# A change to a kernel

A Trainium2 kernel in raw Bass. Each change is traced through the code before it is run; then its result is given, and at the end why.

## The inputs

From the reference program:

~~~python
kernel_name = 'mk_xattn_seq_d4_seqx_r8_95a095'
~~~

The reference program's inputs, by name, type and shape:

~~~text
x: float32 [8, 128, 256]
ctx_2048: float32 [8, 128, 256]
mask_BxS2_bf1: bool [8, 128]
mask_BxS2_ik0: int32 [8, 128]
mask_1x1xSxS2_fc1: float32 [1, 1, 128, 128]
mask_Bx1xSxS2_ff1: float32 [8, 1, 128, 128]
L0_xattn_ln1_w: float32 [256]
L0_xattn_ln1_b: float32 [256]
L0_xattn_q_w: float32 [256, 256]
L0_xattn_q_b: float32 [256]
L0_xattn_k_w: float32 [256, 256]
L0_xattn_k_b: float32 [256]
L0_xattn_v_w: float32 [256, 256]
L0_xattn_v_b: float32 [256]
L0_xattn_cproj_w: float32 [256, 256]
L0_xattn_cproj_b: float32 [256]
L0_xattn_ln2_w: float32 [256]
L0_xattn_ln2_b: float32 [256]
L0_xattn_fc_w: float32 [256, 1024]
L0_xattn_fc_b: float32 [1024]
L0_xattn_proj_w: float32 [1024, 256]
L0_xattn_proj_b: float32 [256]
L1_xattn_q_w: float32 [256, 256]
L1_xattn_q_b: float32 [256]
L1_xattn_kv_w: float32 [256, 512]
L1_xattn_kv_b: float32 [512]
L1_xattn_out_w: float32 [256, 256]
L1_xattn_out_b: float32 [256]
L1_xattn_postnorm_w: float32 [256]
L1_xattn_mlp_w1: float32 [256, 1024]
L1_xattn_mlp_b1: float32 [1024]
L1_xattn_mlp_w2: float32 [1024, 256]
L1_xattn_mlp_b2: float32 [256]
L2_xattn_ln1_scale: float32 [256]
L2_xattn_ln1_offset: float32 [256]
L2_xattn_wq1: float32 [256, 2048]
L2_xattn_bq1: float32 [2048]
L2_xattn_wk1: float32 [256, 2048]
L2_xattn_bk1: float32 [2048]
L2_xattn_wv1: float32 [256, 2048]
L2_xattn_bv1: float32 [2048]
L2_xattn_wo1: float32 [2048, 256]
L2_xattn_bo1: float32 [256]
L2_xattn_bias_k1: float32 [1, 1, 16, 128]
L2_xattn_bias_v1: float32 [1, 1, 16, 128]
L2_xattn_ln2_scale: float32 [256]
L2_xattn_ln2_offset: float32 [256]
L2_xattn_wq2: float32 [256, 2048]
L2_xattn_bq2: float32 [2048]
L2_xattn_wk2: float32 [256, 2048]
L2_xattn_bk2: float32 [2048]
L2_xattn_wv2: float32 [256, 2048]
L2_xattn_bv2: float32 [2048]
L2_xattn_wo2: float32 [2048, 256]
L2_xattn_bo2: float32 [256]
L2_xattn_bias_k2: float32 [1, 1, 16, 128]
L2_xattn_bias_v2: float32 [1, 1, 16, 128]
L2_xattn_ln_mlp_scale: float32 [256]
L2_xattn_ln_mlp_offset: float32 [256]
L2_xattn_w_fc1: float32 [256, 1024]
L2_xattn_b_fc1: float32 [1024]
L2_xattn_w_fc2: float32 [1024, 256]
L2_xattn_b_fc2: float32 [256]
L3_xattn_ln1_s: float32 [256]
L3_xattn_ln1_b: float32 [256]
L3_xattn_w_qkv: float32 [256, 768]
L3_xattn_b_qkv: float32 [768]
L3_xattn_w_ao: float32 [256, 256]
L3_xattn_b_ao: float32 [256]
L3_xattn_ln2_s: float32 [256]
L3_xattn_ln2_b: float32 [256]
L3_xattn_w_q: float32 [256, 256]
L3_xattn_b_q: float32 [256]
L3_xattn_w_kv: float32 [256, 512]
L3_xattn_b_kv: float32 [512]
L3_xattn_w_co: float32 [256, 256]
L3_xattn_b_co: float32 [256]
L3_xattn_ln3_s: float32 [256]
L3_xattn_ln3_b: float32 [256]
L3_xattn_w1: float32 [256, 1024]
L3_xattn_b1: float32 [1024]
L3_xattn_w2: float32 [1024, 256]
L3_xattn_b2: float32 [256]
~~~

## The kernel

This version passes the check below. Parts that the changes do not touch are left out, as marked.

~~~python
import numpy as np
import concourse.bass as bass
from concourse import mybir
from concourse.alu_op_type import AluOpType as ALU
from contextlib import ExitStack, contextmanager
F32 = mybir.dt.float32
F32R = mybir.dt.float32r
ACT = mybir.ActivationFunctionType
AX = mybir.AxisListType
P = 128
B, S, D = 8, 128, 256
H, HD = 16, 16
HK = 128
F = 1024
G = 4
NG = B // G
NS = 2
SB = G // NS
T = SB * S
C = D // P
FC = F // P
HC = P // HD
BANK = 512
BIG = 3.4028234663852886e38
COLS = [("L0_ln1_w", 2), ("L0_ln1_b", 2), ("L0_q_b", 2), ("L0_k_b", 2), ("L0_v_b", 2), ("L0_ln2_w", 2),
# ... lines 26 to 32 left out
NCOL = sum(n for _, n in COLS)
ROWS = ["L0_cproj_b", "L0_proj_b", "L1_out_b", "L1_mlp_b2", "L2_bo1", "L2_bo2", "L2_b_fc2", "L3_b_ao", "L3_b_co",
        "L3_b2"]
WEIGHTS_A = [("L0_q_w", D, D), ("L0_k_w", D, D), ("L0_v_w", D, D), ("L0_cproj_w", D, D), ("L0_fc_w", D, F), ("L0_proj_w", F, D),
             ("L1_q_w", D, D), ("L1_k_w", D, D), ("L1_v_w", D, D), ("L1_out_w", D, D), ("L1_mlp_w1", D, F), ("L1_mlp_w2", F, D)]
WEIGHTS_C = [("L2_w_fc1", D, F), ("L2_w_fc2", F, D), ("L3_w_qkv", D, 3 * D), ("L3_w_ao", D, D), ("L3_w_q", D, D),
             ("L3_w_kv", D, 2 * D), ("L3_w_co", D, D), ("L3_w1", D, F), ("L3_w2", F, D)]
WEIGHT_COLS = sum(k // P * n for _, k, n in WEIGHTS_A)
assert WEIGHT_COLS == sum(k // P * n for _, k, n in WEIGHTS_C)
class Counter:
    def __init__(self, sem, base):
        self.sem, self.base, self.here = sem, base, 0
class Program:
    def __init__(self, nc, ctx, plan):
        self.nc, self.ctx, self.plan, self.found = nc, ctx, plan, {"seed": {}, "events": set()}
        self.engines = {"PE": nc.tensor, "ACT": nc.scalar, "DVE": nc.vector, "POOL": nc.gpsimd, "SP": nc.sync}
        self.counters, self.idle = {}, {}
        self.said = {}
        self.reached = {}
        self.turn, self.step = None, {}
        for name in ["PE", "ACT", "DVE", "POOL"] + list(plan.get("seed", {})):
            self.counter(name)
    def counter(self, name):
        if name not in self.counters:
            sem = self.ctx.enter_context(self.nc.semaphore(f"s_{name}"))
            seed = self.plan.get("seed", {}).get(name, 0)
            if seed:
                self.nc.sync.sem_inc(sem, seed)
            self.counters[name] = Counter(sem, seed)
        return self.counters[name]
    def say(self, name, instr, *events):
        c = self.counter(name)
        by = 1 if name in self.engines else 16
        instr.then_inc(c.sem, by)
        c.here += by
        for event in events:
            self.said[event] = (name, c.here, 0)
            self.found["events"].add(event)
        return instr
    def wait(self, engine, *events):
        most = {}
        for event in events:
            if event not in self.said:
                assert self.turn is None or event not in self.plan.get("events", ()), event
                continue
            name, value, back = self.said[event]
            value -= back * self.step.get(name, 0)
            most[name] = max(most.get(name, value), value)
        for name, value in most.items():
            if self.reached.get((engine, name), value - 1) >= value:
                continue
            self.reached[engine, name] = value
            c = self.counters[name]
            at = c.base + value
            if self.turn is not None and self.step.get(name, 0):
                at = self.turn * self.step[name] + at
            self.engines[engine].wait_ge(c.sem, at)
            if engine == "SP":
                self.wait_ahead(engine)
    def wait_ahead(self, engine):
        if self.turn is None:
            return
        if engine not in self.idle:
            self.idle[engine] = self.ctx.enter_context(self.nc.semaphore(f"idle_{engine}"))
        self.engines[engine].sem_inc(self.idle[engine], 1)
    def everyone(self, but=()):
        for name, c in self.counters.items():
            if name in but or not c.here:
                continue
# ... lines 102 to 104 left out
        keep = {n for n in self.counters if n in but}
        self.said = {e: (n, v + 0, b) for e, (n, v, b) in self.said.items() if n in keep}
        for n, c in self.counters.items():
            if n not in keep:
                c.base, c.here = c.base + c.here, 0
        self.reached = {}
    @contextmanager
    def loop(self, name, turns, but=()):
        self.everyone(but)
        plan = self.plan.get(name, {"step": {}, "said": {}})
        self.step = plan["step"]
        for event, (n, v) in plan["said"].items():
            self.said[event] = (n, v, 1)
        with self.nc.Fori(0, turns) as turn:
            self.turn = turn
            yield turn
        step = {n: c.here for n, c in self.counters.items() if c.here and n not in but}
        assert not self.plan or plan["step"] == step, (name, plan["step"], step)
        self.found[name] = {"step": step, "said": {e: (n, v) for e, (n, v, b) in self.said.items() if not b and n not in but}}
        for n, v in step.items():
            self.found["seed"][n] = max(self.found["seed"].get(n, 0), v)
            self.counters[n].base += (turns - 1) * v
        self.turn, self.step, self.reached = None, {}, {}
        self.said = {e: (n, v, 0) for e, (n, v, b) in self.said.items() if not b}
def staged(n, stages, at=None):
    for t in range(n + max(lag for lag, _ in stages)):
        if at and t in at:
            at[t]()
        for lag, stage in stages:
            if 0 <= t - lag < n:
                stage(t - lag)
def build(nc, ins, out, plan):
    with ExitStack() as ctx:
        p = Program(nc, ctx, plan)
        say, wait = p.say, p.wait
        pe, act, dve, pool, sp = nc.tensor, nc.scalar, nc.vector, nc.gpsimd, nc.sync
        def sb(name, shape, where=ctx, dtype=F32):
            return where.enter_context(nc.sbuf_tensor(name, shape, dtype))
        psum = ctx.enter_context(nc.psum_tensor("psum", [P, 8, BANK], F32))
        def bank(k):
            return psum[:, k, :]
# ... lines 146 to 154 left out
        hT_all = sb("hT_all", [P, C, B * S])
        col, at = {}, 0
        for name, n in COLS:
            col[name] = cols[:, at:at + n]
            at += n
        def row(name):
            return rows[:, ROWS.index(name), :]
        for k in range(2):
            n = min(P, NCOL - k * P)
            say("dma_setup", sp.dma_start(col_rows[0:n, k, :], ins["cols"][k * P:k * P + n, :]), "cols loaded")
        w = {}
        def place_weights(table):
            at = 0
            for name, k, n in table:
                w[name] = weights[:, at:at + k // P * n].rearrange("p (c n) -> p c n", n=n)
                at += k // P * n
        pool.memset(half[:, :], -0.5)
        say("POOL", pool.memset(ident[:, :], 0.0), "ident cleared")
        say("POOL", pool.memset(of_head[:, :], 1.0), "of_head filled")
        wait("POOL", "ident cleared")
        say("POOL", pool.affine_select(out=ident[:, :], in_=ident[:, :], compare_op=ALU.not_equal, fill=1.0,
                                       base=0, pattern=[[-1, P]], channel_multiplier=1), "ident made")
        wait("POOL", "of_head filled")
        say("POOL", pool.affine_select(out=of_head[:, :], in_=of_head[:, :], compare_op=ALU.is_ge, fill=0.0, base=0,
                                       pattern=[[-HD, HC]], channel_multiplier=1), "of_head cut below")
        wait("POOL", "of_head cut below")
        say("POOL", pool.affine_select(out=of_head[:, :], in_=of_head[:, :], compare_op=ALU.is_ge, fill=0.0, base=HD - 1,
                                       pattern=[[HD, HC]], channel_multiplier=-1), "of_head made")
        wait("PE", "ident made")
        wait("PE", "cols loaded")
        for k in range(2):
            n = min(P, NCOL - k * P)
            say("PE", pe.transpose(bank(1)[:, k * P:k * P + n], col_rows[0:n, k, :], ident[0:n, 0:n]), "cols turned")
        wait("DVE", "cols turned")
        say("DVE", dve.tensor_copy(cols[:, :], bank(1)[:, 0:NCOL]), "cols made", "bank 1 drained")
        wait("DVE", "cols made")
        scale16 = float(1.0 / np.sqrt(np.float32(HD)))
        scaleK = float(1.0 / np.sqrt(np.float32(HK)))
        scale_of = {"L0_q_b": scale16, "L1_q_b": 1.0 / HD, "L3_b_q": scale16, "L2_bq1": scaleK, "L2_bq2": scaleK}
        for name, scale in scale_of.items():
            dve.tensor_scalar(col[name], col[name], scale, None, ALU.mult)
        dve.tensor_scalar(col["L3_b_qkv"][:, 0:C], col["L3_b_qkv"][:, 0:C], scale16, None, ALU.mult)
        for j in "12":
            say("DVE", dve.tensor_tensor(col["L2_bk" + j], col["L2_bk" + j], col["L2_bias_k" + j], ALU.subtract), "cols made")
        lin = {"bank": 0, "engine": 0}
        def next_bank(of):
            lin["bank"] += 1
            return of[lin["bank"] % len(of)]
        def next_engine():
            lin["engine"] += 1
            return ("ACT", "DVE")[lin["engine"] % 2]
        ALL = tuple(range(8))
        UPPER = (4, 5, 6, 7)
        LOWER = (0, 1, 2, 3)
        def affine(e, dst, src, scale, bias, *events):
            if e == "ACT":
                i = act.activation(dst, src, ACT.Identity, bias=0.0 if bias is None else bias,
                                   scale=1.0 if scale is None else scale)
            elif bias is None:
                i = dve.tensor_scalar(dst, src, 1.0 if scale is None else scale, None, ALU.mult)
            elif scale is None:
                i = dve.tensor_scalar(dst, src, bias, None, ALU.add)
            else:
                i = dve.tensor_scalar(dst, src, scale, bias, ALU.mult, ALU.add)
            say(e, i, *events)
        def norm(tag, x, batches, xn, st, rms=False):
            eps = 1e-6 if rms else 1e-5
            lo, hi = batches[0], batches[-1] + 1
            mean = st["mv"][:, lo:hi, 0]
            var = st["mv"][:, lo:hi, 1]
            wait("DVE", tag + "x ready")
            for b in batches:
                say("DVE", dve.bn_stats(st["bn"][:, 6 * b:6 * b + 6], x[:, b, :]), tag + "stats")
            wait("DVE", tag + "stats", tag + "ve read")
            p.wait_ahead("DVE")
            for b in batches:
                say("DVE", dve.bn_aggr(st["mv"][:, b, :], st["bn"][:, 6 * b:6 * b + 6]), tag + "moments")
            wait("DVE", tag + "moments")
            if rms:
                say("DVE", dve.tensor_tensor(st["ve"][:, lo:hi], mean, mean, ALU.mult), tag + "mean squared")
                wait("DVE", tag + "mean squared")
                say("DVE", dve.scalar_tensor_tensor(out=st["ve"][:, lo:hi], in0=st["ve"][:, lo:hi], scalar=eps, in1=var,
                                                    op0=ALU.add, op1=ALU.add), tag + "ve")
            else:
                say("DVE", dve.tensor_scalar(st["ve"][:, lo:hi], var, eps, None, ALU.add), tag + "ve")
            wait("POOL", tag + "ve")
            say("POOL", pool.tensor_tensor(st["rstd"][:, lo:hi], st["ve"][:, lo:hi], half[:, 0:hi - lo], ALU.pow),
                tag + "rstd", tag + "ve read")
            wait("DVE", tag + "rstd", tag + "xn turned")
            for b in batches:
                if rms:
                    i = dve.tensor_scalar(xn[:, b, :], x[:, b, :], st["rstd"][:, b:b + 1], None, ALU.mult)
                else:
                    i = dve.tensor_scalar(xn[:, b, :], x[:, b, :], st["mv"][:, b, 0:1], st["rstd"][:, b:b + 1],
                                          ALU.subtract, ALU.mult)
                say("DVE", i, tag + "xn ready", tag + "x normed")
        def to_features(src, ready, turned, dst, dst_ready, dst_free, scale=None, bias=None, banks=ALL, engine=None):
            k = next_bank(banks)
            wait("PE", ready, f"bank {k} drained")
            for c in range(C):
                for b in range(SB):
                    i = pe.transpose(bank(k)[:, (c * SB + b) * P:(c * SB + b + 1) * P], src[:, b, c * P:(c + 1) * P], ident[:, :])
            say("PE", i, f"bank {k} filled", turned)
            e = engine or next_engine()
            wait(e, f"bank {k} filled", *dst_free)
            for c in range(C):
                affine(e, dst[:, c, :], bank(k)[:, c * T:(c + 1) * T], None if scale is None else scale[:, c:c + 1],
                       None if bias is None else bias[:, c:c + 1], dst_ready, f"bank {k} drained")
        def linear_features(wt, src, ready, used, outs, drain, banks=ALL):
            for m in outs[::2]:
                k = next_bank(banks)
                wait("PE", ready, f"bank {k} drained")
                for n in range(2):
                    for c in range(C):
                        i = pe.matmul(bank(k)[:, n * T:(n + 1) * T], wt[:, c, (m + n) * P:(m + n + 1) * P], src[:, c, :],
                                      start=c == 0, stop=c == C - 1)
                say("PE", i, f"bank {k} filled", used)
                drain(m, k)
        def linear_tokens(wt, src, ready, used, banks=ALL):
            k = next_bank(banks)
            wait("PE", ready, f"bank {k} drained")
            for b in range(SB):
                for c in range(C):
                    i = pe.matmul(bank(k)[:, b * D:(b + 1) * D], src[:, c, b * P:(b + 1) * P], wt[:, c, :],
                                  start=c == 0, stop=c == C - 1)
            say("PE", i, f"bank {k} filled", used)
            return k
        class Stream:
            def __init__(self, t, where, n_src):
                def b(name, shape):
                    return sb(t + name, shape, where)
# ... lines 286 to 297 left out
            def fetch(self, turn, k):
                t = self.t
                wait("ACT", t + "x stored", t + "x copied", t + "x normed", t + "x turned", t + "cT used")
                p.wait_ahead("ACT")
                say("ACT", act.copy(self.x[:, :, :], x_all[:, bass.ds(turn * G + k * SB, SB), :]), t + "x ready")
                say("ACT", act.copy(self.cT[:, :, :], ctxT_all[:, :, bass.ds(turn * G * S + k * T, T)]), t + "cT ready")
            def norm(self, x=None, batches=range(SB), rms=False):
                norm(self.t, self.x if x is None else x, list(batches), self.xn, self.st, rms)
            def normed_features(self, scale, bias, banks=ALL):
                t = self.t
                to_features(self.xn, t + "xn ready", t + "xn turned", self.hT, t + "hT ready", [t + "hT used"], scale, bias, banks)
            def residual(self, name):
                t = self.t
                wait("POOL", t + "x ready", t + "xb used", t + "x normed")
                say("POOL", pool.tensor_tensor(self.xb[:, :, :], self.x[:, :, :],
                                               row(name).unsqueeze(1).to_broadcast([P, SB, D]), ALU.add), t + "xb ready", t + "x copied")
            def queries(self, wt, bias, scale, banks=ALL):
                t = self.t
                def drain(m, k):
                    wait("DVE", f"bank {k} filled", t + "qT spread 0", t + "qT spread 1")
                    for n in range(2):
                        affine("DVE", self.qT[:, n, :], bank(k)[:, n * T:(n + 1) * T], scale, bias[:, n:n + 1],
                               t + "qT ready", f"bank {k} drained")
                    self.spread()
                linear_features(wt, self.hT, t + "hT ready", t + "hT used", range(C), drain, banks)
            def spread(self):
                t = self.t
                wait("DVE", t + "qT ready", t + "qm used", t + "aT used")
                for j in range(HC):
                    affine("DVE", self.qm[:, 0, j, :], self.qT[:, 0, :], of_head[:, j:j + 1], None, t + "qm 0 ready", t + "qT spread 0")
                wait("POOL", t + "qT ready", t + "qm used")
                say("POOL", pool.tensor_tensor(self.qm[:, 1, :, :], self.qT[:, 1:2, :].to_broadcast([P, HC, T]),
                                               of_head[:, :].unsqueeze(2).to_broadcast([P, HC, T]), ALU.mult),
                    t + "qm 1 ready", t + "qT spread 1")
            def keys(self, wt, bias, src, ready, used, s, banks=ALL):
                t = self.t
                def drain(m, k):
                    wait("ACT", f"bank {k} filled", t + "kT used")
                    for n in range(2):
                        affine("ACT", self.kT[:, n, s, :], bank(k)[:, n * T:(n + 1) * T], None, bias[:, n:n + 1], t + f"kT {s} ready",
                               f"bank {k} drained")
                linear_features(wt, src, ready, used, range(C), drain, banks)
            def values(self, wt, src, ready, used, s, banks=ALL):
                t = self.t
                k = linear_tokens(wt, src, ready, used, banks)
                wait("ACT", f"bank {k} filled", t + "vaug used")
                affine("ACT", self.vaug[:, s, :, :, 0:HD].rearrange("p b h d -> p (b h) d"),
                       bank(k).rearrange("p (g d) -> p g d", d=HD), None, None, t + "vaug ready", f"bank {k} drained")
            def mlp_up(self, w1, b1, func, outs=range(FC), banks=ALL):
                t = self.t
                def drain(m, k):
                    wait("ACT", f"bank {k} filled", t + "aT used", t + "qm used")
                    for n in range(2):
                        say("ACT", act.activation(self.aT[:, m + n, :], bank(k)[:, n * T:(n + 1) * T], func,
                                                  bias=b1[:, m + n:m + n + 1]), t + "aT ready", f"bank {k} drained")
                linear_features(w1, self.hT, t + "hT ready", t + "hT used", outs, drain, banks)
            def mlp_down(self, w2):
                t = self.t
                k = next_bank(ALL)
                wait("PE", t + "aT ready", f"bank {k} drained")
                for b in range(SB):
                    for c in range(FC):
                        i = pe.matmul(bank(k)[:, b * D:(b + 1) * D], self.aT[:, c, b * P:(b + 1) * P], w2[:, c, :],
                                      start=c == 0, stop=c == FC - 1)
                say("PE", i, f"bank {k} filled", t + "aT used")
                wait("DVE", f"bank {k} filled", t + "xb ready", t + "x copied", t + "x turned", t + "x stored")
                say("DVE", dve.tensor_tensor(self.x[:, :, :], bank(k).rearrange("p (b d) -> p b d", b=SB), self.xb[:, :, :],
                                             ALU.add), t + "x ready", t + "xb used", f"bank {k} drained")
        def attention(streams, sh, n_src, mask_stage, v_bias, w_out, into_xb, after, at):
            per = 8 // n_src
            nk = n_src * S
            n_batch = H // per
            units = [(s, b, k * per // HC, k * per % HC, k % 2) for s in streams for b in range(SB) for k in range(n_batch)]
            def drained(r):
                return f"bank {2 * r} drained", f"bank {2 * r + 1} drained"
            def scores(u):
                s, b, c, h0, r = units[u]
                wait("PE", s.t + f"qm {c} ready", *(s.t + f"kT {n} ready" for n in range(n_src)), *drained(r))
                both = psum[:, 2 * r:2 * r + 2, :].rearrange("p g k -> p (g k)")
                for n in range(per):
                    i = pe.matmul(both[:, n * nk:(n + 1) * nk], s.qm[:, c, h0 + n, b * S:(b + 1) * S],
                                  s.kT[:, c, 0:n_src, b * S:(b + 1) * S], start=True, stop=True)
                say("PE", i, f"banks {r} scored", s.t + "qm used", s.t + "kT used")
# ... lines 381 to 396 left out
            def turn(u):
                v = u % len(sh["tiles"])
                for n in range(2):
                    wait("PE", f"tile {v} exp", f"bank {4 + n} drained")
                    for q in range(4):
                        i = pe.transpose(bank(4 + n)[:, q * P:(q + 1) * P], sh["tiles"][v][:, (4 * n + q) * P:(4 * n + q + 1) * P], ident[:, :])
                    say("PE", i, f"bank {4 + n} filled", f"tile {v} turned")
                    wait("ACT", f"bank {4 + n} filled", f"PT {u % 2} used")
                    say("ACT", act.copy(sh["PT"][:, u % 2, n, :], bank(4 + n)), f"PT {u % 2} {n} ready", f"bank {4 + n} drained")
            def weigh(u):
                s, b, c, h0, _ = units[u]
                if u % n_batch == 0:
                    wait("PE", "bank 6 drained")
                for n in range(per):
                    h = HC * c + h0 + n
                    for src in range(n_src):
                        q = n * n_src + src
                        wait("PE", f"PT {u % 2} {q // 4} ready", s.t + "vaug ready")
                        i = pe.matmul(bank(6)[:, h * 17:(h + 1) * 17], sh["PT"][:, u % 2, q // 4, (q % 4) * P:(q % 4 + 1) * P],
                                      s.vaug[:, src, b, h, :], start=src == 0, stop=src == n_src - 1)
                say("PE", i, "bank 6 filled", f"PT {u % 2} used", s.t + "vaug used")
            def last(stage):
                return lambda u: stage(*units[u][0:2]) if u % n_batch == n_batch - 1 else None
            def divide(s, b):
                t = s.t
                ov = bank(6)[:, 0:H * 17].rearrange("p (h d) -> p h d", d=17)
                wait("DVE", "bank 6 filled", t + "on turned")
                say("DVE", dve.reciprocal(s.rec[:, :].unsqueeze(2), ov[:, :, 16:17]), t + "rec")
                wait("DVE", t + "rec")
                say("DVE", dve.tensor_tensor(s.on[:, :].rearrange("p (h d) -> p h d", d=HD), ov[:, :, 0:HD],
                                             s.rec[:, :].unsqueeze(2).to_broadcast([P, H, HD]), ALU.mult), t + "on ready", "bank 6 drained")
            def features(s, b):
                t = s.t
                wait("PE", t + "on ready", "bank 7 drained")
                for c in range(C):
                    i = pe.transpose(bank(7)[:, c * P:(c + 1) * P], s.on[:, c * P:(c + 1) * P], ident[:, :])
                say("PE", i, "bank 7 filled", t + "on turned")
                wait("DVE", "bank 7 filled", t + f"OT {b} used")
                for c in range(C):
                    affine("DVE", s.OT[:, b, c, :], bank(7)[:, c * P:(c + 1) * P], None, v_bias[:, c:c + 1], t + f"OT {b} ready", "bank 7 drained")
            def project(s, b):
                t = s.t
                wait("PE", t + f"OT {b} ready", "bank 7 drained")
                for c in range(C):
                    i = pe.matmul(bank(7)[:, 0:D], s.OT[:, b, c, :], w_out[:, c, :], start=c == 0, stop=c == C - 1)
                say("PE", i, "bank 7 filled", t + f"OT {b} used")
                wait("DVE", "bank 7 filled", t + "xb ready", *([] if into_xb else [t + "x copied", t + "x turned"]))
                say("DVE", dve.tensor_tensor((s.xb if into_xb else s.x)[:, b, :], bank(7)[:, 0:D], s.xb[:, b, :], ALU.add),
                    t + "x ready", t + "xb used", "bank 7 drained")
                after(s, b)
            staged(len(units), [(2, turn), (0, scores), (0, softmax), (3, weigh), (3, last(divide)), (4, last(features)),
                                (5, last(project))], at)
        def shared_buffers(where, t):
            return {"tiles": [sb(f"{t}tile{k}", [P, 2 * BANK], where) for k in range(3)],
                    "PT": sb(t + "PT", [P, 2, 2, BANK], where), "max": sb(t + "max", [P, 2, 8], where)}
        def block(streams, sh, project_in, n_src, mask_stage, v_bias, w_out, row_out, into_xb, rms, meanwhile, started=False):
            for s in streams[1:] if started else streams:
                s.residual(row_out)
            if not started:
                project_in(streams[0], ALL)
            n_units = NS * SB * 2 * n_src
            at = {2: lambda: project_in(streams[1], UPPER)}
            at.update({n_units + (2 if n_src == 1 else 0) + k: f for k, f in enumerate(meanwhile)})
            attention(streams, sh, n_src, mask_stage, v_bias, w_out, into_xb,
                      lambda s, b: s.norm(s.xb if into_xb else s.x, [b], rms), at)
        class MLP:
            def __init__(self, streams, scale_bias, w1, b1, func, w2, row_out, after=lambda s: None, loaded=()):
                self.streams, self.scale_bias, self.up, self.w2 = streams, scale_bias, (w1, b1, func), w2
                self.row_out, self.after, self.loaded = row_out, after, loaded
            def begin(self, banks=LOWER):
                wait("PE", *self.loaded)
                first = self.streams[0]
                first.residual(self.row_out)
                first.normed_features(*self.scale_bias, banks)
            def meanwhile(self):
                first = self.streams[0]
                return [self.begin] + [lambda outs=outs: first.mlp_up(*self.up, outs, LOWER) for outs in (range(FC // 2), range(FC // 2, FC))]
            def rest(self):
                first, second = self.streams
                second.residual(self.row_out)
                second.normed_features(*self.scale_bias)
                first.mlp_down(self.w2)
                self.after(first)
                second.mlp_up(*self.up)
                second.mlp_down(self.w2)
                self.after(second)
            def all(self):
                self.begin(ALL)
                self.streams[0].mlp_up(*self.up)
                self.rest()
        raw = {f"{n}{k}": sb(f"raw {n}{k}", [P, C, HK]) for n in "qk" for k in range(2)}
        raw["v"], raw["o"] = sb("raw v", [P, C, 2 * HK]), sb("raw o", [P, 2, D])
        def load_qk_weights(j, k, head):
            for n in "qk":
                wait("SP", f"w{n}{k} cut")
                say(f"dma_w{n}{k}", sp.dma_start(raw[f"{n}{k}"][:, :, :], ins[f"w{n}{j}"].rearrange("(c p) n -> p c n", p=P)[:, :, bass.ds(head * HK, HK)]),
                    f"w{n}{k} loaded")
        def load_first(j):
            load_qk_weights(j, 1, 0)
        with ExitStack() as scope:
            streams = [Stream(f"A{k} ", scope, 2) for k in range(NS)]
            sh = shared_buffers(scope, "A ")
            m0 = sb("m0", [P, B, S], scope)
            m1 = sb("m1", [P, B, 2, S], scope)
            m0_raw = sh["tiles"][0][:, 0:B * S // 4].bitcast(mybir.dt.uint8)
            m1_raw = sh["tiles"][1][:, :].bitcast(mybir.dt.int32)
            place_weights(WEIGHTS_A)
            ctx_raw = hT_all[:, :, :].rearrange("p c t -> p (c t)").rearrange("p (b d) -> p b d", b=B)
            say("dma_ctx", sp.dma_start(ctx_raw, ins["ctx"].rearrange("b s d -> s b d")), "ctx loaded")
            say("dma_x", sp.dma_start(x_all[:, :, :], ins["x"].rearrange("b s d -> s b d")), "x loaded")
            late, done = ("L0 attention weights", "L0 MLP weights", "L1 weights"), 0
            for counter, n in zip(late, (4, 6, len(WEIGHTS_A))):
                until = sum(k // P * cols_ for _, k, cols_ in WEIGHTS_A[:n])
                say(counter, sp.dma_start(weights[:, done:until], ins["weights_a"][:, done:until]), counter)
                done = until
                if n == 4:
                    say("dma_setup2", sp.dma_start(m0_raw, ins["mask_bf1"].partition_broadcast(P)), "key masks loaded")
                    say("dma_setup2", sp.dma_start(m1_raw, ins["mask_ik0"].partition_broadcast(P)), "key masks loaded")
                    say("dma_setup2", sp.dma_start(rows[:, :, :].rearrange("p a b -> p (a b)"), ins["rows"].partition_broadcast(P)),
                        "key masks loaded")
            for n in range(B // SB):
                to_features(ctx_raw[:, n * SB:(n + 1) * SB, :], "ctx loaded", "ctx turned", ctxT_all[:, :, n * T:(n + 1) * T], "ctxT ready", [])
            say("POOL", pool.memset(m1[:, :, 1, :], 0.0), "m1 cleared")
            wait("DVE", "key masks loaded")
            dve.tensor_scalar(m0[:, :, :].rearrange("p b s -> p (b s)"), m0_raw, 0.0, -BIG, ALU.is_equal, ALU.mult)
            say("DVE", dve.tensor_scalar(m1[:, :, 0, :], m1_raw.rearrange("p (b s) -> p b s", b=B), 0.0, -BIG, ALU.is_equal,
                                         ALU.mult), "masks made")
            load_first(1)
            with p.loop("A", NG, but=late + ("dma_wq1", "dma_wk1")) as turn:
                for k, s in enumerate(streams):
                    s.fetch(turn, k)
                    s.norm()
                def key_mask(mask, n):
                    def stage(s, b, sc, tv, per, nk, v, drained):
                        i = turn * G + streams.index(s) * SB + b
                        mb = mask[:, bass.ds(i, 1), :].to_broadcast([P, per, nk])
                        say("DVE", dve.tensor_tensor(tv, sc, mb, ALU.add), f"tile {v} masked", *drained)
                    return stage
                def project_in0(s, banks):
                    t = s.t
                    wait("PE", "L0 attention weights")
                    s.normed_features(col["L0_ln1_w"], col["L0_ln1_b"], banks)
                    s.queries(w["L0_q_w"], col["L0_q_b"], scale16, banks)
                    s.keys(w["L0_k_w"], col["L0_k_b"], s.cT, t + "cT ready", t + "cT used", 0, banks)
                    s.values(w["L0_v_w"], s.cT, t + "cT ready", t + "cT used", 0, banks)
                mlp = MLP(streams, (col["L0_ln2_w"], col["L0_ln2_b"]), w["L0_fc_w"], col["L0_fc_b"], ACT.Gelu_apprx_tanh,
                          w["L0_proj_w"], "L0_proj_b", loaded=("L0 MLP weights",))
                block(streams, sh, project_in0, 1, key_mask(m0, 1), col["L0_v_b"], w["L0_cproj_w"], "L0_cproj_b", False, False,
                      mlp.meanwhile())
                mlp.rest()
                def project_in1(s, banks):
                    t = s.t
                    wait("PE", "L1 weights")
                    to_features(s.x, t + "x ready", t + "x turned", s.hT, t + "hT ready", [t + "hT used"], banks=banks)
                    s.queries(w["L1_q_w"], col["L1_q_b"], 1.0 / HD, banks)
                    for n, (src, name) in enumerate(((s.cT, "cT"), (s.hT, "hT"))):
                        s.keys(w["L1_k_w"], col["L1_k_b"], src, f"{t}{name} ready", f"{t}{name} used", n, banks)
                        s.values(w["L1_v_w"], src, f"{t}{name} ready", f"{t}{name} used", n, banks)
                mlp = MLP(streams, (col["L1_postnorm_w"], None), w["L1_mlp_w1"], col["L1_mlp_b1"], ACT.Gelu_apprx_tanh,
                          w["L1_mlp_w2"], "L1_mlp_b2", lambda s: s.norm())
                block(streams, sh, project_in1, 2, key_mask(m1[:, :, :, :].rearrange("p b n s -> p b (n s)"), 2), col["L1_v_b"],
                      w["L1_out_w"], "L1_out_b", True, True, mlp.meanwhile())
                mlp.rest()
                for k, s in enumerate(streams):
                    t = s.t
                    to_features(s.xn, t + "xn ready", t + "xn turned", hT_all[:, :, bass.ds(turn * G * S + k * T, T)], t + "hT_all", [],
                                col["L2_ln1_scale"], col["L2_ln1_offset"], engine="DVE")
                    wait("POOL", t + "x ready")
                    p.wait_ahead("POOL")
                    say("POOL", pool.tensor_tensor(x_all[:, bass.ds(turn * G + k * SB, SB), :], s.x[:, :, :],
                                                   row("L2_bo1").unsqueeze(1).to_broadcast([P, SB, D]), ALU.add), t + "x stored")
        p.everyone()
        place_weights(WEIGHTS_C)
        with ExitStack() as scope:
            NP_ = H // 2
            PIECE = WEIGHT_COLS // (NP_ - 2)
            def b2(name, shape):
                return sb(f"B {name}", shape, scope)
            def parts(name, shape):
                return [sb(f"B {name} {part}", shape, scope, F32R) for part in ("hi", "lo")]
            PASSES = ((0, 0), (0, 1), (1, 0))
            cut = {n: parts(n, [P, 2, t.shape[-1]]) for n, t in raw.items()}
            hT, cT = parts("hT", [P, C, B * S]), parts("cT", [P, C, B * S])
            qT = [b2(f"qT{k}", [P, B * S]) for k in range(2)]
            kT = [b2(f"kT{k}", [P, B * S]) for k in range(2)]
            vv = b2("v", [P, B, 2 * HK])
            tiles = [b2(f"tile{k}", [P, B * S]) for k in range(2)]
            PT = b2("PT", [P, 2, 2, BANK])
            OT = [parts(f"OT{k}", [P, B * S]) for k in range(2)]
            st2 = {n: b2(n, [P, 2, B]) for n in ("max", "own", "sum", "rec")}
            bv = b2("bv", [P, H * HK])
            bcol = b2("bcol", [P, 2, 2])
            bvcol = b2("bvcol", [P, 2])
            norm_st = [{n: b2(n + str(k), shape) for n, shape in (("bn", [P, 6 * SB]), ("mv", [P, SB, 2]), ("ve", [P, SB]), ("rstd", [P, SB]))}
                       for k in range(2)]
            xs, xn = ([t[:, n * SB * D:(n + 1) * SB * D].rearrange("p (b d) -> p b d", b=SB) for t in tiles] for n in range(2))
            def cut_all(src, dst, name):
                for c in range(C):
                    say("ACT", act.copy(dst[0][:, c, :], src[:, c, :]), f"{name} hi")
                    wait("DVE", f"{name} hi")
                    say("DVE", dve.tensor_tensor(dst[1][:, c, :], src[:, c, :], dst[0][:, c, :], ALU.subtract), f"{name} cut")
            def cut_weights(n):
                wait("POOL", f"w{n} loaded", f"{n} projected")
                p.wait_ahead("POOL")
                say("POOL", pool.tensor_copy(cut[n][0][:, :, :], raw[n][:, :, :]), f"w{n} hi")
                wait("POOL", f"w{n} hi")
                say("POOL", pool.tensor_tensor(cut[n][1][:, :, :], raw[n][:, :, :], cut[n][0][:, :, :], ALU.subtract), f"w{n} cut")
            def cross_attention(j):
                def load_qk_biases(k, head):
                    wait("POOL", f"q {k} ready", f"k {k} ready")
                    p.wait_ahead("POOL")
                    pool.tensor_copy(bcol[:, k, 0:1], col[f"L2_bq{j}"][:, bass.ds(head, 1)])
                    say("POOL", pool.tensor_copy(bcol[:, k, 1:2], col[f"L2_bk{j}"][:, bass.ds(head, 1)]), f"bias {k} ready")
                def load_v(turn):
                    wait("SP", "wv cut")
                    say("dma_wv", sp.dma_start(raw["v"][:, :, :], ins[f"wv{j}"].rearrange("(c p) n -> p c n", p=P)[:, :, bass.ds(turn * 2 * HK, 2 * HK)]),
                        "wv loaded")
                def load_o(turn):
                    wait("SP", "wo cut")
                    say("dma_wo", sp.dma_start(raw["o"][:, :, :], ins[f"wo{j}"].rearrange("(h p) n -> p h n", p=P)[:, bass.ds(turn * 2, 2), :]),
                        "wo loaded")
                def load_bias_v(turn):
                    wait("POOL", "OT 0 ready", "OT 1 ready")
                    p.wait_ahead("POOL")
                    say("POOL", pool.tensor_copy(bvcol[:, :], col[f"L2_bias_v{j}"][:, bass.ds(turn * 2, 2)]), "bias_v ready")
# ... lines 622 to 635 left out
                def values(n, turn, b_):
                    wait("PE", "wv cut", f"bank {b_} drained")
                    for k in range(2):
                        for c in range(C):
                            for cp, wp in PASSES:
                                i = pe.matmul(bank(b_)[:, k * 2 * HK:(k + 1) * 2 * HK], cT[cp][:, c, (2 * n + k) * S:(2 * n + k + 1) * S],
                                              cut["v"][wp][:, c, :], start=(c, cp, wp) == (0, 0, 0), stop=c == C - 1 and cp == 1)
                    say("PE", i, f"bank {b_} filled", "v projected")
                    wait("DVE", f"bank {b_} filled", "v 1 weighed")
                    say("DVE", dve.tensor_tensor(vv[:, 2 * n:2 * n + 2, :], bank(b_).rearrange("p (k d) -> p k d", k=2),
                                                 bv[:, bass.ds(turn * 2 * HK, 2 * HK)].unsqueeze(1).to_broadcast([P, 2, 2 * HK]), ALU.add),
                        f"bank {b_} drained", "v ready")
                def scores(h):
                    wait("PE", f"q {1 - h} ready", f"k {1 - h} ready", f"bank {2 * h} drained", f"bank {2 * h + 1} drained")
                    for b in range(B):
                        i = pe.matmul(bank(2 * h + b // 4)[:, (b % 4) * S:(b % 4 + 1) * S], qT[h][:, b * S:(b + 1) * S],
                                      kT[h][:, b * S:(b + 1) * S], start=True, stop=True)
                    say("PE", i, f"bank {2 * h} filled", f"head {h} scored")
# ... lines 654 to 667 left out
                def divide_by_sum(h):
                    own, total, rec = (st2[n][:, h, :] for n in ("own", "sum", "rec"))
                    tv = tiles[h][:, :].rearrange("p (b k) -> p b k", k=S)
                    wait("DVE", f"tile {h} exp")
                    say("DVE", dve.tensor_reduce(total, tv, AX.X, ALU.add), f"keys' sum {h}")
                    wait("DVE", f"keys' sum {h}")
                    say("DVE", dve.tensor_tensor(total, total, own, ALU.add), f"sum {h} ready")
                    wait("DVE", f"sum {h} ready", f"tile {h} divided")
                    say("DVE", dve.reciprocal(rec, total), f"rec {h} ready")
                    wait("POOL", f"rec {h} ready")
                    say("POOL", pool.tensor_tensor(tv, tv, rec.unsqueeze(2).to_broadcast([P, B, S]), ALU.mult), f"tile {h} divided")
                def turn_weights(h):
                    for n in range(2):
                        wait("PE", f"tile {h} divided", f"bank {4 + n} drained")
                        for k in range(4):
                            i = pe.transpose(bank(4 + n)[:, k * P:(k + 1) * P], tiles[h][:, (4 * n + k) * P:(4 * n + k + 1) * P], ident[:, :])
                        say("PE", i, f"bank {4 + n} filled", f"tile {h} turned")
                        wait("ACT", f"bank {4 + n} filled", f"v {h} weighed")
                        say("ACT", act.copy(PT[:, h, n, :], bank(4 + n)), f"PT {h} {n} ready", f"bank {4 + n} drained")
# ... lines 687 to 699 left out
                def output(n, b_):
                    wait("PE", "wo cut", "OT 0 ready", "OT 1 ready", f"bank {b_} drained")
                    for k in range(2):
                        for h in range(2):
                            for op, wp in PASSES:
                                i = pe.matmul(bank(b_)[:, k * D:(k + 1) * D], OT[h][op][:, (2 * n + k) * S:(2 * n + k + 1) * S],
                                              cut["o"][wp][:, h, :], start=(h, op, wp) == (0, 0, 0), stop=h == 1 and op == 1)
                    say("PE", i, f"bank {b_} filled", "o projected")
                    wait("DVE", f"bank {b_} filled", f"x {n} added")
                    say("DVE", dve.tensor_tensor(x_all[:, 2 * n:2 * n + 2, :], x_all[:, 2 * n:2 * n + 2, :],
                                                 bank(b_).rearrange("p (k d) -> p k d", k=2), ALU.add), f"x {n} added", f"bank {b_} drained")
                def pair(turn, first, last):
                    load_qk_weights(j, 0, turn * 2 + 1)
                    load_qk_biases(0, turn * 2 + 1)
# ... lines 714 to 719 left out
                    cut_weights("k0")
                    if first:
                        wait("POOL", "bv loaded")
                        say("POOL", pool.tensor_tensor(bv[:, :], bv[:, :], PT[:, :, :, :].rearrange("p a b c -> p (a b c)"),
# ... lines 724 to 727 left out
                    exponentials(0)
                    if not first:
                        output(0, 4)
                        output(1, 5)
                    project("q", 0, 1, (6, 7))
                    project("k", 0, 1, (4, 5))
                    if not first:
                        output(2, 6)
                        output(3, 7)
# ... lines 737 to 764 left out
                project("k", 1, 0, (2, 3))
                pair(0, True, False)
                with p.loop(f"B{j}", NP_ - 2) as turn:
                    if j == 1:
                        say("weights C", sp.dma_start(weights[:, bass.ds(turn * PIECE, PIECE)], ins["weights_c"][:, bass.ds(turn * PIECE, PIECE)]))
                    pair(turn + 1, False, False)
                pair(NP_ - 1, False, True)
                for n in range(4):
                    output(n, n)
            cross_attention(1)
            load_first(2)
            p.everyone()
            for n in range(B // SB):
                x_, t = xs[n % 2], f"N{n % 2} "
                wait("ACT", t + "x normed")
                say("ACT", act.copy(x_[:, :, :], x_all[:, n * SB:(n + 1) * SB, :]), t + "x ready")
                norm(t, x_, list(range(SB)), xn[n % 2], norm_st[n % 2])
                wait("POOL", t + "x ready")
                pool.tensor_tensor(x_all[:, n * SB:(n + 1) * SB, :], x_all[:, n * SB:(n + 1) * SB, :],
                                   row("L2_bo2").unsqueeze(1).to_broadcast([P, SB, D]), ALU.add)
                to_features(xn[n % 2], t + "xn ready", t + "xn turned", hT_all[:, :, n * T:(n + 1) * T], t + "hT_all", [],
                            col["L2_ln2_scale"], col["L2_ln2_offset"])
            p.everyone()
            cross_attention(2)
        p.everyone()
        with ExitStack() as scope:
            streams = [Stream(f"C{k} ", scope, 1) for k in range(NS)]
            sh = shared_buffers(scope, "C ")
            ms = sb("ms", [P, 2, 1, S], scope)
            mc = sb("mc", [P, 2, B, S], scope)
            mg = sb("mg", [P, 2, G, S], scope)
            say("dma_masks", sp.dma_start(ms[:, 0, 0, :], ins["mask_fc1"]), "masks loaded")
            say("dma_masks", sp.dma_start(mc[:, 0, :, :], ins["mask_ff1"].rearrange("b q k -> q b k")), "masks loaded")
            wait("DVE", "masks loaded")
            for m in (ms, mc):
                say("DVE", dve.tensor_scalar(m[:, 1, :, :], m[:, 0, :, :], 10000.0, -10000.0, ALU.mult, ALU.add), "masks made")
            with p.loop("C", NG) as turn:
                for k, s in enumerate(streams):
                    s.fetch(turn, k)
                    s.norm()
                wait("POOL", "group mask used")
                p.wait_ahead("POOL")
                say("POOL", pool.tensor_copy(mg[:, :, :, :], mc[:, :, bass.ds(turn * G, G), :]), "group mask")
                MLP(streams, (col["L2_ln_mlp_scale"], col["L2_ln_mlp_offset"]), w["L2_w_fc1"], col["L2_b_fc1"], ACT.Gelu,
                    w["L2_w_fc2"], "L2_b_fc2", lambda s: s.norm()).all()
                def float_mask(mask, which):
                    def stage(s, b, sc, tv, per, nk, v, drained):
                        i = which(streams.index(s) * SB + b)
                        wait("DVE", "group mask")
                        say("DVE", dve.tensor_tensor(tv, sc, mask[:, 0, i:i + 1, :].to_broadcast([P, per, S]), ALU.mult),
                            f"tile {v} multiplied", *drained)
                        wait("DVE", f"tile {v} multiplied")
                        say("DVE", dve.tensor_tensor(tv, tv, mask[:, 1, i:i + 1, :].to_broadcast([P, per, S]), ALU.add),
                            f"tile {v} masked", "group mask used")
                    return stage
                def project_self(s, banks):
                    wt, bq, t = w["L3_w_qkv"], col["L3_b_qkv"], s.t
                    s.normed_features(col["L3_ln1_s"], col["L3_ln1_b"], banks)
                    s.queries(wt[:, :, 0:D], bq[:, 0:2], scale16, banks)
                    s.keys(wt[:, :, D:2 * D], bq[:, 2:4], s.hT, t + "hT ready", t + "hT used", 0, banks)
                    s.values(wt[:, :, 2 * D:3 * D], s.hT, t + "hT ready", t + "hT used", 0, banks)
                def project_cross(s, banks):
                    wt, bk, t = w["L3_w_kv"], col["L3_b_kv"], s.t
                    s.normed_features(col["L3_ln2_s"], col["L3_ln2_b"], banks)
                    s.queries(w["L3_w_q"], col["L3_b_q"], scale16, banks)
                    s.keys(wt[:, :, 0:D], bk[:, 0:2], s.cT, t + "cT ready", t + "cT used", 0, banks)
                    s.values(wt[:, :, D:2 * D], s.cT, t + "cT ready", t + "cT used", 0, banks)
                first = streams[0]
                mlp = MLP(streams, (col["L3_ln3_s"], col["L3_ln3_b"]), w["L3_w1"], col["L3_b1"], ACT.Gelu_apprx_tanh,
                          w["L3_w2"], "L3_b2")
                block(streams, sh, project_self, 1, float_mask(ms, lambda i: 0), col["L3_b_qkv"][:, 4:6], w["L3_w_ao"],
                      "L3_b_ao", False, False, [lambda: first.residual("L3_b_co"), lambda: project_cross(first, LOWER)])
                block(streams, sh, project_cross, 1, float_mask(mg, lambda i: i), col["L3_b_kv"][:, 2:4], w["L3_w_co"],
                      "L3_b_co", False, False, mlp.meanwhile(), started=True)
                mlp.rest()
                for k, s in enumerate(streams):
                    wait("SP", s.t + "x ready")
                    say(f"dma_out{k}", sp.dma_start(out.rearrange("b s d -> s b d")[:, bass.ds(turn * G + k * SB, SB), :], s.x[:, :, :]), s.t + "x stored")
        p.everyone()
        return p.found
INPUTS = {
    "x": (B, S, D), "ctx": (B, S, D), "mask_bf1": (B * S,), "mask_ik0": (B * S,), "mask_fc1": (S, S),
    "mask_ff1": (B, S, S), "cols": (NCOL, P), "rows": (len(ROWS) * D,),
    "bv1": (H * HK,), "bv2": (H * HK,), "bias_v1": (H * HK,), "bias_v2": (H * HK,),
    "wq1": (D, H * HK), "wk1": (D, H * HK), "wv1": (D, H * HK), "wo1": (H * HK, D),
    "wq2": (D, H * HK), "wk2": (D, H * HK), "wv2": (D, H * HK), "wo2": (H * HK, D),
    "weights_a": (P, WEIGHT_COLS), "weights_c": (P, WEIGHT_COLS),
}
INPUT_TYPES = {"mask_bf1": mybir.dt.uint8, "mask_ik0": mybir.dt.int32}
def declare_and_build(nc, plan):
    ins = {n: nc.dram_tensor(f"in_{n}", s, INPUT_TYPES.get(n, F32), kind="ExternalInput").ap() for n, s in INPUTS.items()}
    out = nc.dram_tensor("out_0", (B, S, D), F32, kind="ExternalOutput").ap()
    return build(nc, ins, out, plan)
def kernel(**inputs):
    import concourse.bacc as bacc
    from concourse.bass_utils import run_bass_kernel_spmd as run
    plan = declare_and_build(bacc.Bacc("TRN2", target_bir_lowering=False, num_devices=1), {})
    nc = bacc.Bacc("TRN2", target_bir_lowering=False, num_devices=1)
    declare_and_build(nc, plan)
    full = {k.replace("_xattn", ""): np.asarray(v) for k, v in inputs.items()}
    kvw, kvb = full["L1_kv_w"].reshape(D, D, 2), full["L1_kv_b"].reshape(D, 2)
    full["L1_k_w"], full["L1_v_w"], full["L1_k_b"], full["L1_v_b"] = kvw[..., 0], kvw[..., 1], kvb[:, 0], kvb[:, 1]
    arrays = {
        "x": full["x"], "ctx": full["ctx_2048"], "mask_bf1": full["mask_BxS2_bf1"].view(np.uint8).reshape(-1),
        "mask_ik0": full["mask_BxS2_ik0"].reshape(-1), "mask_fc1": full["mask_1x1xSxS2_fc1"].reshape(S, S),
        "mask_ff1": full["mask_Bx1xSxS2_ff1"].reshape(B, S, S),
        "cols": np.concatenate([full[n].reshape(-1, P) for n, _ in COLS]),
        "rows": np.concatenate([full[n].reshape(-1) for n in ROWS]),
    }
    for name, table in (("weights_a", WEIGHTS_A), ("weights_c", WEIGHTS_C)):
        arrays[name] = np.concatenate([full[n].reshape(k // P, P, cols).transpose(1, 0, 2).reshape(P, -1) for n, k, cols in table], axis=1)
    for n in INPUTS:
        if n not in arrays:
            src = full[n] if n in full else full["L2_" + n]
            arrays[n] = src.reshape(INPUTS[n])
    arrays = {f"in_{n}": np.ascontiguousarray(a) for n, a in arrays.items()}
    r = run(nc, [arrays], core_ids=[0])
    return r.results[0]["out_0"]
~~~

## The check

Each version is built for the chip and then run in the instruction-level simulator with its race detector on. The run must end, and the outputs must be finite and agree with the reference within bounds. A version can fail by a data race, a semaphore race, a deadlock, NaN or inf, wrong values, a read of memory that it has not written, or a refusal by the build. The simulator fills memory that was never written with NaN and refuses most reads of bytes that still belong to an earlier tile.

## Change 1, to the kernel above

~~~diff
--- before.py
+++ after.py
@@ -205,6 +205,7 @@
             return ("ACT", "DVE")[lin["engine"] % 2]
         ALL = tuple(range(8))
         UPPER = (4, 5, 6, 7)
+        FEED = (2, 3, 4)
         LOWER = (0, 1, 2, 3)
         def affine(e, dst, src, scale, bias, *events):
             if e == "ACT":
@@ -453,9 +454,10 @@
             for s in streams[1:] if started else streams:
                 s.residual(row_out)
             if not started:
-                project_in(streams[0], ALL)
+                list(project_in(streams[0], ALL))
             n_units = NS * SB * 2 * n_src
-            at = {2: lambda: project_in(streams[1], UPPER)}
+            second = project_in(streams[1], UPPER)
+            at = {k: lambda: next(second, None) for k in FEED}
             at.update({n_units + (2 if n_src == 1 else 0) + k: f for k, f in enumerate(meanwhile)})
             attention(streams, sh, n_src, mask_stage, v_bias, w_out, into_xb,
                       lambda s, b: s.norm(s.xb if into_xb else s.x, [b], rms), at)
@@ -536,7 +538,9 @@
                     t = s.t
                     wait("PE", "L0 attention weights")
                     s.normed_features(col["L0_ln1_w"], col["L0_ln1_b"], banks)
+                    yield
                     s.queries(w["L0_q_w"], col["L0_q_b"], scale16, banks)
+                    yield
                     s.keys(w["L0_k_w"], col["L0_k_b"], s.cT, t + "cT ready", t + "cT used", 0, banks)
                     s.values(w["L0_v_w"], s.cT, t + "cT ready", t + "cT used", 0, banks)
                 mlp = MLP(streams, (col["L0_ln2_w"], col["L0_ln2_b"]), w["L0_fc_w"], col["L0_fc_b"], ACT.Gelu_apprx_tanh,
@@ -548,7 +552,9 @@
                     t = s.t
                     wait("PE", "L1 weights")
                     to_features(s.x, t + "x ready", t + "x turned", s.hT, t + "hT ready", [t + "hT used"], banks=banks)
+                    yield
                     s.queries(w["L1_q_w"], col["L1_q_b"], 1.0 / HD, banks)
+                    yield
                     for n, (src, name) in enumerate(((s.cT, "cT"), (s.hT, "hT"))):
                         s.keys(w["L1_k_w"], col["L1_k_b"], src, f"{t}{name} ready", f"{t}{name} used", n, banks)
                         s.values(w["L1_v_w"], src, f"{t}{name} ready", f"{t}{name} used", n, banks)
@@ -820,20 +826,24 @@
                 def project_self(s, banks):
                     wt, bq, t = w["L3_w_qkv"], col["L3_b_qkv"], s.t
                     s.normed_features(col["L3_ln1_s"], col["L3_ln1_b"], banks)
+                    yield
                     s.queries(wt[:, :, 0:D], bq[:, 0:2], scale16, banks)
+                    yield
                     s.keys(wt[:, :, D:2 * D], bq[:, 2:4], s.hT, t + "hT ready", t + "hT used", 0, banks)
                     s.values(wt[:, :, 2 * D:3 * D], s.hT, t + "hT ready", t + "hT used", 0, banks)
                 def project_cross(s, banks):
                     wt, bk, t = w["L3_w_kv"], col["L3_b_kv"], s.t
                     s.normed_features(col["L3_ln2_s"], col["L3_ln2_b"], banks)
+                    yield
                     s.queries(w["L3_w_q"], col["L3_b_q"], scale16, banks)
+                    yield
                     s.keys(wt[:, :, 0:D], bk[:, 0:2], s.cT, t + "cT ready", t + "cT used", 0, banks)
                     s.values(wt[:, :, D:2 * D], s.cT, t + "cT ready", t + "cT used", 0, banks)
                 first = streams[0]
                 mlp = MLP(streams, (col["L3_ln3_s"], col["L3_ln3_b"]), w["L3_w1"], col["L3_b1"], ACT.Gelu_apprx_tanh,
                           w["L3_w2"], "L3_b2")
                 block(streams, sh, project_self, 1, float_mask(ms, lambda i: 0), col["L3_b_qkv"][:, 4:6], w["L3_w_ao"],
-                      "L3_b_ao", False, False, [lambda: first.residual("L3_b_co"), lambda: project_cross(first, LOWER)])
+                      "L3_b_ao", False, False, [lambda: first.residual("L3_b_co"), lambda: list(project_cross(first, LOWER))])
                 block(streams, sh, project_cross, 1, float_mask(mg, lambda i: i), col["L3_b_kv"][:, 2:4], w["L3_w_co"],
                       "L3_b_co", False, False, mlp.meanwhile(), started=True)
                 mlp.rest()
~~~

### Trace

1. Hunks in order.
- `FEED = (2, 3, 4)` is new: a tuple of step numbers for `staged`.
- `block`: the first stream's projection is run by `list(...)`. The second becomes a generator `second`, advanced by `next(second, None)` at t = 2, 3, 4 instead of all at t = 2. It draws from UPPER = (4, 5, 6, 7).
- `project_in0`, `project_in1`, `project_self`, `project_cross`: two `yield`s each, after the features and after the queries.
- The L3 `meanwhile` entry becomes `list(project_cross(first, LOWER))`.
- No buffer, semaphore, shape or index is added; what moves is which step draws which bank.

2. Does every piece run? Three `next` calls cover two yields and the tail; the third ends the generator and returns the default None. The lambdas do not use `k`, so late binding is harmless. `list` drains the first stream's generators, the `meanwhile` one included. Every caller is converted, and all pieces are emitted.

3. Is the second stream ready for its scores? With n_src = 1 there are 2·2·2 = 8 units and stream 1 starts at u = 4, scored at t = 4. `staged` calls `at[t]()` before the stages, so keys and values at t = 4 come before `scores(4)`. With n_src = 2 there are 16 units and stream 1 starts at u = 8. The `at` keys for `meanwhile` start at 10 and 16, so none collides. This closes.

4. What else holds UPPER banks at t = 3 and 4? `turn` uses 4 and 5, starting at t = 2, and fills and drains each inside one call. `features` and `project` use 7, first at t = 5 (n_src = 1) or t = 7. `weigh` uses bank 6 from t = 3, and it keeps partial results there: `if u % n_batch == 0: wait("PE", "bank 6 drained")`, with the drain only in `divide` after the batch's last unit. Bank 6 is therefore held from `weigh(0)` at t = 3 to `divide` at t = 4 (n_batch 2) or t = 6 (n_batch 4). The t = 4 piece now falls inside that hold. Question: does it draw bank 6?

5. L0, by count of `lin["bank"]`. Four context `to_features` give 1 to 4. The first stream takes 5 to 8. Second stream: features 9 → UPPER[1] = 5; queries 10 → 6 at t = 3, before `weigh(0)`, which waits for that drain; keys 11 → 7; values 12 → 4. `turn(2)` waits "bank 4 drained", and bank 7 is waited for by `features`. L0 is clear.

6. L1. The MLP takes 13 (begin), 14 to 17 (`mlp_up`), 18, 19, 20 to 23, 24. The first stream takes 25 to 30. Second: features 31 → 7, queries 32 → 4, then at t = 4 keys 33 → 5, values 34 → 6, keys 35 → 7, values 36 → 4. Four successive draws modulo 4 hit bank 6 whatever the start.

`weigh(0)` has left heads 0 to 3 in columns 0:68. `linear_tokens` waits "bank 6 drained", an old event that is already met, then writes columns 0:256 and 256:512 with start set. Heads 0 to 3 of stream 0, batch 0 are lost, and `divide` later reads value projections there. The numbers stay finite but are wrong.

7. Is L1 also a race between the ACT drain of values 34 and `weigh(1)` writing columns 68:136? `weigh(1)` does not wait for bank 6, since 1 % 4 is not 0. But `turn(2)`, earlier on PE in the same step, waits "bank 4 drained", now set by the ACT drain of values 36, which is later on ACT than the drain of 34. The Trainium skill states ScalarE's queue is strict FIFO, so that read is ordered first. In L1 only the overwrite remains.

8. L3, by the same count. After 36: L1's MLP 37 to 48, the `hT_all` turns 49 and 50, the four mid-B turns 51 to 54. The printed calls in phase B name explicit banks; `project`'s body is left out. Loop C: `MLP.all` takes 55 to 66, the first `project_self` 67 to 70. Second: features 71 → 7, queries 72 → 4, keys 73 → 5, values 74 → 6 at t = 4. `weigh(0)` has left heads 0 to 7 in columns 0:136, so the overwrite occurs again.

9. Does anything order the ACT drain of values 74, which reads all 512 columns of bank 6, before `weigh(1)` on PE, which writes columns 136:272? PE waits in between:
- `turn(2)`, n = 0: "bank 4 drained", from `turn(1)` at t = 3.
- `turn(2)`, n = 1: "bank 5 drained", from the keys 73 drain, before the values drain on ACT.
- `scores(4)`: "kT 0 ready", the same keys drain; the qm event from DVE at t = 3; bank 0 and 1 drains from earlier softmax work.
- `weigh(1)`: "PT 1 0 ready" and "PT 1 1 ready" from t = 3, and stream 0's "vaug ready".

None reaches the ACT count of the values drain, and `1 % 2` skips the bank 6 wait. The omitted softmax body stands between, but no printed PE wait covers it. PE writes bytes that ACT may still be reading; the skill's PSUM page also makes one bank and quadrant shared by two engines a collision.

10. Cross attention in L3: first via LOWER 75 to 78, second 79 → 7, 80 → 4, 81 → 5, 82 → 6. The pattern of step 9 repeats.

11. Weighing. The overwrite of partial attention output is certain in L1 and would show only when outputs are compared. The unordered ACT read against the PE write in bank 6 in loop C would be reported by the race detector during the run, ahead of the comparison. The forecast is a data race on PSUM bank 6, with finite wrong values as the next candidate should the omitted lines shift the L3 bank count.

Verdict before the run: it fails with a data race (chance of passing: 3 in 100).

### Result

The version failed with a data race.

~~~text
PsumBankConflict: PSUM bank conflict (core 0): PE WRITE(psum) and the earlier Activation READ(psum) both use PSUM bank 6, partitions 0-31, and nothing orders them: the earlier instruction is Activation instruction #548 and engine PE is only synchronized with Activation instructions through #547.
Prior Instruction I-6670 : ACT Activation wait:S[s_PE]>=R[Activation_tmp_6667] out=[dt.float32@C1 vaug_set:[[544, 128], [17, 32], [1, 16]]] in=[dt.float32@psum_set+3072:[[4096, 128], [1, 512]], 0, 1, 0] func=ActivationFunctionType.Identity  update:S[s_ACT]++1
Current Instruction I-6724 :  PE Matmult out=[dt.float32@psum_set+3208:[[4096, 128], [1, 17]]] in=[dt.float32@C0 vaug_set+136:[[544, 128], [1, 17]], dt.float32@C PT_set+1024:[[2048, 128], [1, 128]]] start_tensor_calc=True stop_tensor_calc=True tile_size=(128, 128) tile_position=(0, 0) 
~~~

## Trying a fix

Step 9 found this fault: ACT #548 is the values drain, reading 512 columns of bank 6 (byte 3072), and the PE matmul at byte 3208 is head 8 of `weigh(1)`, column 136. Draws issued while `weigh` holds bank 6 must avoid it, which also cures step 6's overwrite; extra waits would not.

~~~diff
--- before.py
+++ after.py
@@ -457,5 +457,5 @@
                 list(project_in(streams[0], ALL))
             n_units = NS * SB * 2 * n_src
-            second = project_in(streams[1], UPPER)
+            second = project_in(streams[1], tuple(k for k in UPPER if k != 6))
             at = {k: lambda: next(second, None) for k in FEED}
             at.update({n_units + (2 if n_src == 1 else 0) + k: f for k, f in enumerate(meanwhile)})
~~~

The second stream now draws only banks 4, 5 and 7. `turn(2)` waits for the latest drains of 4 and 5, and `features` first takes bank 7 at t = 5 and waits likewise, so `weigh` holds bank 6 alone in L0, L1 and both L3 blocks. Draw counts and engine choices stay. The new risk is reuse modulo 3, but every fill waits for its bank's drain. The omitted softmax lines remain a small risk. Chance of passing: 93 in 100.

The patched version passed the check.

The pass bears out that keeping the second stream's draws off bank 6 cures the fault; the patched version was not run on a chip. It keeps all three pieces at t = 2, 3 and 4 and gives up one of four rotating banks. "byte 3072" and "byte 3208" are false: these are fp32 element offsets, since a row of 8 × 512 elements prints as 4096. The omitted softmax lines stayed a guess.

## Why change 1 failed

The rule: a bank that collects partial results over several units must receive no other draw between its first write and `divide`, since the draw overwrites them; and here nothing ordered `weigh(1)` after the draw's drain, since "bank 6 drained" is waited for only where `u % n_batch == 0`. Before the change, every second-stream draw was issued at t = 2, so `weigh(0)`'s wait at t = 3 covered them.

A chip would be harmed too: the skill's PSUM page makes a TensorE write and a ScalarE read in one bank and quadrant at once a collision error with wrong data.

The trace in hindsight. The forecast was right, and step 9 decided it. The bank 6 that the run reported settles the doubt that step 8's count passed over phase B's `project`, whose body is left out. Step 9 also left the softmax body open, and the message shows that nothing in it orders the pair. The overwrite named in steps 6 and 8 was not shown, since the run stopped first; the patched version does not have it, because the second stream no longer draws bank 6.

To carry over. When projection work is spread over later pipeline steps, check each rotating bank draw against any bank held open across steps, and whether the holder waits for a drain at every unit or only at the first of a batch.
